# Deeper x staging for the 1x1-conv attention kernel: four staging slots, plain float32 products for the first 128 channels of V, and a reordered tile schedule at the batch boundary

A Trainium2 kernel in raw Bass, reviewed for correctness before it was run.

## The reference

~~~python
import numpy as np
import jax
import jax.numpy as jnp
def _softmax(x, axis=-1):
    return jax.nn.softmax(x, axis=axis)
def _gelu(x):
    return jax.nn.gelu(x, approximate=True)
def _silu(x):
    return jax.nn.silu(x)
def _sigmoid(x):
    return jax.nn.sigmoid(x)
def _layernorm(x, axis=-1, eps=1e-5):
    m = jnp.mean(x, axis=axis, keepdims=True)
    v = jnp.var(x, axis=axis, keepdims=True)
    return (x - m) / jnp.sqrt(v + eps)
def _scatter_add(tgt, idx, src, axis=0):
    return tgt.at[idx].add(src)
def _segment_sum(src, seg, n):
    return jax.ops.segment_sum(src, seg, n)
kernel_name = 'mk_conv_seq_d1_conv_nchw192_8aa788'
def setup_inputs(seed: int = 0):
    np.random.seed(seed)
    _w = jnp.asarray
    def _rec_inputs():
        import jax
        import jax.numpy as jnp
        _gk = jax.random.key(seed)
        x = -0.0001538 + 1 * jax.random.normal(jax.random.fold_in(_gk, 1), (8, 192, 64, 64), jnp.float32)
        return x
    x = _rec_inputs()
    def _L0_conv_setup():
        import jax, jax.numpy as jnp
        import numpy as np
        LATENT = 96
        RDK = LATENT ** 0.5
        key = jax.random.key(seed)
        k1, k2, k3, k4, k5 = jax.random.split(key, 5)
        B, C, H, W = (8, 192, 64, 64)
        x = jax.random.normal(k1, (B, C, H, W), dtype=jnp.float32)
        Wt = jax.random.normal(k2, (3 * LATENT, C), dtype=jnp.float32) * 0.05
        bt = jax.random.normal(k3, (3 * LATENT,), dtype=jnp.float32) * 0.05
        Wd = jax.random.normal(k4, (C, LATENT), dtype=jnp.float32) * 0.05
        bd = jax.random.normal(k5, (C,), dtype=jnp.float32) * 0.05
        return {'x': x, 'Wt': Wt, 'bt': bt, 'Wd': Wd, 'bd': bd}
    _L0_conv_all = _L0_conv_setup()
    _L0_conv_in = {k: v for k, v in _L0_conv_all.items() if k in ('Wt', 'bt', 'Wd', 'bd', )}
    del _L0_conv_all
    return {
        "x": x,
        "L0_conv_Wt": _L0_conv_in["Wt"],
        "L0_conv_bt": _L0_conv_in["bt"],
        "L0_conv_Wd": _L0_conv_in["Wd"],
        "L0_conv_bd": _L0_conv_in["bd"],
    }
def reference(x, L0_conv_Wt, L0_conv_bt, L0_conv_Wd, L0_conv_bd):
    import jax
    import jax.numpy as jnp
    def _L0_conv_ref(x, Wt, bt, Wd, bd):
        import jax, jax.numpy as jnp
        import numpy as np
        LATENT = 96
        RDK = LATENT ** 0.5
        B, C, H, W = x.shape
        N = H * W
        t = jnp.einsum('bchw,oc->bohw', x, Wt) + bt[None, :, None, None]
        Q = t[:, :LATENT]
        V = t[:, LATENT:2 * LATENT]
        K = t[:, 2 * LATENT:]
        Qf = Q.reshape(B, LATENT, N)
        Vf = V.reshape(B, LATENT, N)
        Kf = K.reshape(B, LATENT, N)
        score = jnp.einsum('bcq,bck->bqk', Qf, Kf) / jnp.asarray(RDK, x.dtype)
        index = jax.nn.softmax(score, axis=1)
        out = jnp.einsum('bcq,bqk->bck', Vf, index).reshape(B, LATENT, H, W)
        out = jnp.einsum('bchw,oc->bohw', out, Wd) + bd[None, :, None, None]
        return out + x
    def _gn(v, G=32, eps=1e-5):
        B_, C_, H_, W_ = v.shape
        g = v.reshape(B_, G, C_ // G, H_, W_)
        m = jnp.mean(g, axis=(2, 3, 4), keepdims=True)
        s = jnp.var(g, axis=(2, 3, 4), keepdims=True)
        return ((g - m) / jnp.sqrt(s + eps)).reshape(v.shape)
    def _ln_c(v, eps=1e-6):
        m = jnp.mean(v, axis=1, keepdims=True)
        s = jnp.var(v, axis=1, keepdims=True)
        return (v - m) / jnp.sqrt(s + eps)
    def _ln_t(v, eps=1e-5):
        m = jnp.mean(v, axis=-1, keepdims=True)
        s = jnp.var(v, axis=-1, keepdims=True)
        return (v - m) / jnp.sqrt(s + eps)
    def _to_tokens(v):
        B_, C_, H_, W_ = v.shape
        return v.reshape(B_, C_, H_ * W_).transpose(0, 2, 1)
    def _from_tokens(t, like):
        B_, C_, H_, W_ = like.shape
        return t.transpose(0, 2, 1).reshape(B_, C_, H_, W_)
    x = _L0_conv_ref(x, L0_conv_Wt, L0_conv_bt, L0_conv_Wd, L0_conv_bd)
    return x
_drawn_inputs = setup_inputs
def setup_inputs(seed=0):
    import zlib
    import numpy as np
    out = dict(_drawn_inputs(seed))
    spreads = {}
    factors = {'L0_conv_Wt': 4.226}
    for name, (base, spread) in spreads.items():
        noise = np.random.default_rng([zlib.crc32(name.encode()), seed]).standard_normal(out[name].shape)
        drawn = base * np.exp(spread * noise) if base else spread * noise
        out[name] = jnp.asarray(drawn.astype(out[name].dtype))
    for name, factor in factors.items():
        out[name] = (out[name] * factor).astype(out[name].dtype)
    return out
~~~

## The kernel before

This version passed the check below.

~~~python
from contextlib import ExitStack
import concourse.bass as bass
from concourse import mybir
F32 = mybir.dt.float32
F32R = mybir.dt.float32r
ALU = mybir.AluOpType
ACT = mybir.ActivationFunctionType
AX = mybir.AxisListType
def attention_conv_kernel(nc, x, wt, bt, wd, out):
    B, C, N = x.shape
    L = wd.shape[0] - 1
    W3 = 3 * L
    P = 128
    R = C - P
    HALVES = 2
    CH = C // HALVES
    CHUNK = 512
    CHUNKS = N // CHUNK
    QT = N // P
    KT = CHUNK // P
    QB = N // CHUNK
    MAXES = KT * QB
    VG = 4
    MADE = 3 * QB
    SCALE = float(L) ** -0.5
    RING = 4
    LAG = 2
    STAGES = 2
    XRING = 4
    INVERT_SLOT = 6
    PROJECT_SLOT = [16, 19]
    MAX_IN_SLOT = [[n for n in range(MAXES) if 1 + n * 26 // MAXES == t] for t in range(QT)]
    LAST_PROJECT_SLOT = [16, 17]
    LAST_MAX_IN_SLOT = [[t - 6] if t >= 6 else [] for t in range(QT)]
    TILES = [(kind, i) for i in range(QB - 1) for kind in "kqv"]
    TILES = TILES[:-1] + [("q", QB - 1), ("v", QB - 2), ("v", QB - 1), ("k", QB - 1)]
    TILE_SLOTS = {("k", 0): 3}
    for i in range(QB - 1):
        TILE_SLOTS.setdefault(("k", i), 4 * i + (3 if i == 4 else 2))
        TILE_SLOTS["q", i] = 4 * i + 4
        TILE_SLOTS["v", i] = 4 * i + (6 if i == 3 else 5)
    del TILE_SLOTS["v", QB - 2]
    TILE_IN_SLOT = {t: TILES.index(tile) for tile, t in TILE_SLOTS.items()}
    SPLIT_IN_SLOT = {max(0, 4 * i - 2): i for i in range(QB)}
    IN_SLOTS = len(TILE_IN_SLOT)
    Q_LAST = TILES.index(("q", QB - 1))
    TILE_BANK = []
    for u in range(len(TILES)):
        TILE_BANK.append(0 if u == 0 or TILES[u] == ("v", 3) else 1 - TILE_BANK[-1])
    BEFORE_PROJECT = TILES.index(("k", 3))
    AFTER_PROJECT = TILES.index(("k", 4))
    def tile_before(u):
        return max([w + 1 for w in range(u) if TILE_BANK[w] == TILE_BANK[u]], default=0)
    def last_q(n):
        return TILES.index(("q", n // KT)) + 1
    FIRST_LEFT = QT - 6
    TAIL = [("tile", IN_SLOTS), ("pv", QT - 2), ("max", FIRST_LEFT), ("max", FIRST_LEFT + 1), ("pv", QT - 1),
            ("max", MAXES - 4), ("max", MAXES - 3), ("tile", IN_SLOTS + 1), ("max", MAXES - 2), ("max", MAXES - 1),
            ("tile", IN_SLOTS + 2), ("tile", IN_SLOTS + 3)]
    START = []
    for u, (kind, i) in enumerate(TILES[:IN_SLOTS - 2]):
        START.append(("tile", u))
        if kind == "v":
            START += [("max", n) for n in range(KT * i, KT * i + KT)]
    START += [("tile", IN_SLOTS - 2), ("tile", IN_SLOTS - 1)] + [("max", n) for n in range(KT * (QB - 2), FIRST_LEFT)]
    START += [e for e in TAIL if e[0] != "pv"]
    y_view = out.rearrange("b (h c) n -> b c h n", h=HALVES)
    x_view = x.rearrange("b (h c) n -> b c h n", h=HALVES)
    ctx = ExitStack()
    with ctx:
        def sb(name, shape, dt=F32):
            return ctx.enter_context(nc.sbuf_tensor(name, shape, dt))
        def bank(name):
            return ctx.enter_context(nc.psum_tensor(name, [P, CHUNK], F32))
        def sem(name):
            return ctx.enter_context(nc.semaphore(name))
        x_stage = sb("x_stage", [P, STAGES, 2, CHUNK])
        x_hi = sb("x_hi", [P, XRING, 2, CHUNK], F32R)
        x_lo = sb("x_lo", [P, XRING, 2, CHUNK], F32R)
        wa_hi = sb("wa_hi", [P, W3], F32R)
        wa_lo = sb("wa_lo", [P, W3], F32R)
        wb_mix = sb("wb_mix", [P, W3], F32R)
        wb_bias = sb("wb_bias", [R + 2, W3], F32R)
        bias_lo = sb("bias_lo", [R + 2, W3], F32R)
        wd_hi = sb("wd_hi", [L + 1, C], F32R)
        wd_lo = sb("wd_lo", [L + 1, C], F32R)
        q_hi = sb("q_hi", [L + 1, N], F32R)
        q_lo = sb("q_lo", [L, N], F32R)
        k_hi = sb("k_hi", [L + 1, N], F32R)
        k_lo = sb("k_lo", [L, N], F32R)
        v_hi = sb("v_hi", [P, QT, L + 2], F32R)
        v_lo = sb("v_lo", [P, QT, L + 2], F32R)
        k_max = sb("k_max", [L, KT, P], F32R)
        part_max = sb("part_max", [P, KT, QB])
        neg_max = sb("neg_max", [P, KT], F32R)
        p_hi = sb("p_hi", [P, RING, CHUNK], F32R)
        p_lo = sb("p_lo", [P, RING, CHUNK], F32R)
        acc_sb = sb("acc_sb", [L + 1, CHUNK])
        sums = sb("sums", [P, KT])
        inverse = sb("inverse", [P, KT])
        inverse_row = sb("inverse_row", [1, CHUNK])
        inverse_all = sb("inverse_all", [P, CHUNK])
        att = sb("att", [L + 1, CHUNK])
        att_hi = sb("att_hi", [L + 1, CHUNK], F32R)
        att_lo = sb("att_lo", [L + 1, CHUNK], F32R)
        x_res = sb("x_res", [CH, HALVES, CHUNK])
        y_sb = sb("y_sb", [CH, HALVES, CHUNK])
        wa_in = x_stage[:, 0, 0, 0:W3]
        wb_in = x_stage[:, 0, 1, 0:W3]
        bias_in = x_stage[R:R + 2, 1, 0, 0:W3]
        wd_in = x_stage[0:L + 1, 1, 1, 0:C]
        s_bank = [bank(f"s_bank{i}") for i in range(RING)]
        m_bank = [bank(f"m_bank{i}") for i in range(2)]
        y_bank = bank("y_bank")
        acc_bank = bank("acc_bank")
        tile_banks = [s_bank[RING - 1], y_bank]
        def s_of(t, making):
            return s_bank[t % (RING - 1 if making else RING)][:, :]
        weights_in = sem("weights_in")
        w_hi_done = sem("w_hi_done")
        w_lo_done = sem("w_lo_done")
        bias_moved = sem("bias_moved")
        ones_set = sem("ones_set")
        x_in = [sem(f"x_in{i}") for i in range(STAGES)]
        x_hi_done = sem("x_hi_done")
        x_lo_done = sem("x_lo_done")
        made = sem("made")
        hi_done = sem("hi_done")
        lo_done = sem("lo_done")
        k_copied = sem("k_copied")
        max_made = sem("max_made")
        max_taken = sem("max_taken")
        neg_max_done = sem("neg_max_done")
        max_row_in = sem("max_row_in")
        s_made = sem("s_made")
        p_hi_done = sem("p_hi_done")
        p_done = sem("p_done")
        p_lo_done = sem("p_lo_done")
        pv_done = sem("pv_done")
        acc_out = sem("acc_out")
        sums_in = sem("sums_in")
        inverse_done = sem("inverse_done")
        inverse_row_in = sem("inverse_row_in")
        inverse_spread = sem("inverse_spread")
        att_done = sem("att_done")
        y_made = sem("y_made")
        x_res_in = sem("x_res_in")
        y_done = sem("y_done")
        y_out = sem("y_out")
        def cols(j):
            return bass.ds(j * CHUNK, CHUNK)
        def is_zero(v):
            return isinstance(v, int) and v == 0
        def walk(eng, start, chunk):
            start()
            chunk(0, 0, 0, first=True)
            with eng.Fori(0, B - 1) as b:
                c = b * CHUNKS
                with eng.Fori(1, CHUNKS - 1) as j:
                    chunk(c + j, b, j)
                chunk(c + CHUNKS - 1, b, CHUNKS - 1, making=True)
                chunk(c + CHUNKS, b + 1, 0, first=True)
            c = (B - 1) * CHUNKS
            with eng.Fori(1, CHUNKS - 1) as j:
                chunk(c + j, B - 1, j)
            chunk(c + CHUNKS - 1, B - 1, CHUNKS - 1, final=True)
        def load_x(eng, b, j):
            stage = j % STAGES
            for dst, c0, c1, part in ((slice(0, R), P, C, 1), (slice(R, P), P, C, 1), (slice(0, P), 0, P, 0)):
                eng.dma_start(x_stage[dst, stage, part, :], x[b, c0:c1, cols(j)]).then_inc(x_in[stage], 16)
        block = ctx.enter_context(nc.Block())
        @block.sync
        def _(sp):
            def y_stored(c):
                sp.wait_ge(y_out, 16 * (c + 1))
            def move_max_row(c, j, stored=None):
                sp.wait_ge(neg_max_done, c + 1)
                if stored is not None:
                    y_stored(stored)
                row = k_hi[L:L + 1, cols(j)].rearrange("o (p t) -> o p t", t=KT)
                sp.dma_start(row.bitcast(F32), neg_max[:, :].bitcast(F32)).then_inc(max_row_in, 16)
            def finish(c, b, j):
                sp.dma_start(x_res[:, :, :], x_view[b, :, :, cols(j)]).then_inc(x_res_in, 16)
                sp.wait_ge(acc_out, c + 1)
                sp.dma_start(sums[:, :], acc_sb[0:1, :].rearrange("o (p t) -> o p t", t=KT)).then_inc(sums_in, 16)
                sp.wait_ge(inverse_done, c + 1)
                sp.dma_start(inverse_row[0:1, :].rearrange("o (p t) -> o p t", t=KT), inverse[:, :])\
                    .then_inc(inverse_row_in, 16)
                sp.wait_ge(inverse_row_in, 16 * (c + 1))
                sp.dma_start(inverse_all[:, :], inverse_row[0:1, None, :].to_broadcast([1, P, CHUNK]))\
                    .then_inc(inverse_spread, 16)
                sp.wait_ge(y_done, HALVES * (c + 1))
                sp.dma_start(y_view[b, :, :, cols(j)], y_sb[:, :, :]).then_inc(y_out, 16)
            def start():
                move_max_row(0, 0)
            def chunk(c, b, j, first=False, making=False, final=False):
                if making:
                    sp.wait_ge(x_lo_done, 2 * QB * (b + 1))
                    for i in range(STAGES):
                        load_x(sp, b + 1, i)
                if not first:
                    finish(c - 1, b, j - 1)
                elif not is_zero(c):
                    finish(c - 1, b - 1, CHUNKS - 1)
                if final:
                    y_stored(c - 1)
                else:
                    move_max_row(c + 1, 0 if making else j + 1, None if is_zero(c) else c - 1)
            for src, dst in ((wt[0:P, :], wa_in), (wt[P:C, :], wb_in[0:R, :]), (wt[P:C, :], wb_in[R:P, :]),
                             (bt.to_broadcast([2, W3]), bias_in), (wd, wd_in)):
                sp.dma_start(dst, src).then_inc(weights_in, 16)
            sp.wait_ge(w_lo_done, 4)
            for j in range(STAGES):
                load_x(sp, 0, j)
            sp.dma_start(wb_bias[R + 1:R + 2, :].bitcast(F32), bias_lo[R:R + 1, :].bitcast(F32)).then_inc(bias_moved, 16)
            walk(sp, start, chunk)
            finish(B * CHUNKS - 1, B - 1, CHUNKS - 1)
            y_stored(B * CHUNKS - 1)
        @block.gpsimd
        def _(pool):
            def split_x(b, j):
                pool.wait_ge(x_hi_done, QB * b + j + 1)
                for part, rows in ((0, P), (1, R)):
                    nc.gpsimd.tensor_tensor(x_lo[0:rows, j % XRING, part, :], x_stage[0:rows, j % STAGES, part, :],
                                            x_hi[0:rows, j % XRING, part, :], ALU.subtract).then_inc(x_lo_done, 1)
            def finish(c):
                pool.wait_ge(inverse_spread, 16 * (c + 1))
                for dst in (att, att_hi):
                    nc.gpsimd.tensor_tensor(dst[:, :], acc_sb[:, :], inverse_all[0:L + 1, :], ALU.mult)\
                        .then_inc(att_done, 1)
                pool.wait_ge(att_done, 3 * c + 2)
                nc.gpsimd.tensor_tensor(att_lo[:, :], att[:, :], att_hi[:, :], ALU.subtract).then_inc(att_done, 1)
            def start():
                for j in range(QB):
                    split_x(0, j)
            def chunk(c, b, j, first=False, making=False, final=False):
                if making:
                    for i in range(3):
                        split_x(b + 1, i)
                if not is_zero(c):
                    finish(c - 1)
                if making:
                    for i in range(3, QB):
                        split_x(b + 1, i)
            nc.gpsimd.memset(v_hi[:, :, 0:1].bitcast(F32), 1.0).then_inc(ones_set, 1)
            nc.gpsimd.memset(v_lo[:, :, 0:1].bitcast(F32), 0.0).then_inc(ones_set, 1)
            walk(pool, start, chunk)
            finish(B * CHUNKS - 1)
        @block.tensor
        def _(pe):
            def max_product(c, n):
                if n == 0:
                    pe.wait_ge(k_copied, c + 1)
                if n >= 2:
                    pe.wait_ge(max_taken, MAXES * c + n - 1)
                kt, qb = n % KT, n // KT
                nc.tensor.matmul(m_bank[n % 2][:, :], k_max[:, kt, :], q_hi[0:L, qb * CHUNK:(qb + 1) * CHUNK],
                                 start=True, stop=True).then_inc(max_made, 1)
            def max_product_made(b, n):
                if n % KT == 0:
                    pe.wait_ge(hi_done, MADE * b + last_q(n))
                max_product(CHUNKS * b, n)
            def make_tile(b, u, c=None):
                kind, i = TILES[u]
                if tile_before(u):
                    pe.wait_ge(lo_done, MADE * b + tile_before(u))
                if u == AFTER_PROJECT and c is not None:
                    pe.wait_ge(y_done, HALVES * c)
                pe.wait_ge(x_lo_done, 2 * (QB * b + i + 1))
                r = i % XRING
                dst = tile_banks[TILE_BANK[u]]
                if kind == "v":
                    s = slice(L, 2 * L)
                    for t in range(VG):
                        q = slice(t * P, (t + 1) * P)
                        o = dst[:, t * L:(t + 1) * L]
                        nc.tensor.matmul(o, x_hi[:, r, 0, q], wa_hi[:, s], start=True, stop=False)
                        nc.tensor.matmul(o, x_hi[:, r, 0, q], wa_lo[:, s], start=False, stop=False)
                        nc.tensor.matmul(o, x_lo[:, r, 0, q], wa_hi[:, s], start=False, stop=False)
                        nc.tensor.matmul(o, x_hi[:, r, 1, q], wb_mix[:, s], start=False, stop=False)
                        last = nc.tensor.matmul(o, x_lo[0:R + 2, r, 1, q], wb_bias[:, s], start=False, stop=True)
                else:
                    s = slice(0, L) if kind == "q" else slice(2 * L, 3 * L)
                    o = dst[0:L, :]
                    nc.tensor.matmul(o, wa_hi[:, s], x_hi[:, r, 0, :], start=True, stop=False)
                    nc.tensor.matmul(o, wa_lo[:, s], x_hi[:, r, 0, :], start=False, stop=False)
                    nc.tensor.matmul(o, wa_hi[:, s], x_lo[:, r, 0, :], start=False, stop=False)
                    nc.tensor.matmul(o, wb_mix[:, s], x_hi[:, r, 1, :], start=False, stop=False)
                    last = nc.tensor.matmul(o, wb_bias[:, s], x_lo[0:R + 2, r, 1, :], start=False, stop=True)
                last.then_inc(made, 1)
            def start():
                for what, n in START:
                    if what == "tile":
                        make_tile(0, n)
                    else:
                        max_product_made(0, n)
            def add_pv(c, t):
                pe.wait_ge(p_lo_done, QT * c + t + 1)
                for i, (v, p) in enumerate(((v_hi, p_hi), (v_lo, p_hi), (v_hi, p_lo))):
                    last = nc.tensor.matmul(acc_bank[0:L + 1, :], v[:, t, 0:L + 1], p[:, t % RING, :],
                                            start=(t == 0 and i == 0), stop=(t == QT - 1 and i == 2))
                last.then_inc(pv_done, 1)
            def project(c, h):
                if h == 0:
                    pe.wait_ge(att_done, 3 * (c + 1))
                else:
                    pe.wait_ge(y_done, HALVES * c + h)
                s = slice(h * CH, (h + 1) * CH)
                nc.tensor.matmul(y_bank[0:CH, :], wd_hi[:, s], att_hi[:, :], start=True, stop=False)
                nc.tensor.matmul(y_bank[0:CH, :], wd_lo[:, s], att_hi[:, :], start=False, stop=False)
                nc.tensor.matmul(y_bank[0:CH, :], wd_hi[:, s], att_lo[:, :], start=False, stop=True)\
                    .then_inc(y_made, 1)
            def chunk(c, b, j, first=False, making=False, final=False):
                pe.wait_ge(max_row_in, 16 * (c + 1))
                if first:
                    pe.wait_ge(lo_done, MADE * b + Q_LAST + 1)
                projects = LAST_PROJECT_SLOT if making else PROJECT_SLOT
                for t in range(QT):
                    if first and t == RING - 1:
                        pe.wait_ge(lo_done, MADE * (b + 1))
                    q = slice(t * P, (t + 1) * P)
                    dst = s_of(t, making)
                    nc.tensor.matmul(dst, q_hi[:, q], k_hi[:, cols(j)], start=True, stop=False)
                    nc.tensor.matmul(dst, q_hi[0:L, q], k_lo[:, cols(j)], start=False, stop=False)
                    nc.tensor.matmul(dst, q_lo[:, q], k_hi[0:L, cols(j)], start=False, stop=True).then_inc(s_made, 1)
                    if not making and not final:
                        for n in MAX_IN_SLOT[t]:
                            max_product(c + 1, n)
                    if t in projects and not is_zero(c):
                        if making and t == projects[0]:
                            pe.wait_ge(lo_done, MADE * (b + 1) + BEFORE_PROJECT + 1)
                        project(c - 1, projects.index(t))
                    if t == LAG and not is_zero(c):
                        pe.wait_ge(acc_out, c)
                    if t >= LAG:
                        add_pv(c, t - LAG)
                    elif t == 0 and not first:
                        for w in range(QT - LAG, QT):
                            add_pv(c - 1, w)
                    if making:
                        for n in LAST_MAX_IN_SLOT[t]:
                            max_product_made(b + 1, n)
                        if t in TILE_IN_SLOT:
                            make_tile(b + 1, TILE_IN_SLOT[t], c)
                if making:
                    for what, n in TAIL:
                        if what == "tile":
                            make_tile(b + 1, n)
                        elif what == "pv":
                            add_pv(c, n)
                        else:
                            max_product_made(b + 1, n)
                elif final:
                    for t in range(QT - LAG, QT):
                        add_pv(c, t)
            pe.wait_ge(w_lo_done, 4)
            pe.wait_ge(w_hi_done, 4)
            pe.wait_ge(bias_moved, 16)
            pe.wait_ge(ones_set, 4)
            walk(pe, start, chunk)
            for h in range(HALVES):
                project(B * CHUNKS - 1, h)
        @block.scalar
        def _(act):
            def split_x(b, j):
                if 1 <= j < QB - 1:
                    act.wait_ge(x_lo_done, 2 * (QB * b + j))
                    load_x(act, b, j + 1)
                if j >= XRING:
                    act.wait_ge(made, MADE * b + max(u for u, (_, i) in enumerate(TILES) if i == j - XRING) + 1)
                act.wait_ge(x_in[j % STAGES], 48 * (QB // STAGES * b + j // STAGES + 1))
                nc.scalar.activation(x_hi[:, j % XRING, :, :], x_stage[:, j % STAGES, :, :], ACT.Copy)\
                    .then_inc(x_hi_done, 1)
            def copy_k(c, j):
                src = k_hi[0:L, cols(j)].rearrange("l (p t) -> l t p", t=KT)
                nc.scalar.activation(k_max[:, :, :], src, ACT.Copy).then_inc(k_copied, 1)
            def store_acc(c):
                act.wait_ge(pv_done, QT * (c + 1))
                nc.scalar.activation(acc_sb[:, :], acc_bank[0:L + 1, :], ACT.Copy).then_inc(acc_out, 1)
            def tile_hi(b, u):
                kind, i = TILES[u]
                act.wait_ge(made, MADE * b + u + 1)
                src = tile_banks[TILE_BANK[u]]
                if kind == "v":
                    nc.scalar.activation(v_hi[:, i * VG:(i + 1) * VG, 1:L + 1],
                                         src[:, 0:VG * L].rearrange("p (t l) -> p t l", t=VG), ACT.Copy)\
                        .then_inc(hi_done, 1)
                else:
                    dst = q_hi if kind == "q" else k_hi
                    nc.scalar.activation(dst[0:L, i * CHUNK:(i + 1) * CHUNK], src[0:L, :], ACT.Copy)\
                        .then_inc(hi_done, 1)
                if u == 0:
                    act.wait_ge(hi_done, MADE * b + 1)
                    copy_k(b * CHUNKS, 0)
            def start():
                split_x(0, 0)
                for u, (kind, i) in enumerate(TILES):
                    if kind == "k" and i < QB - 1:
                        split_x(0, i + 1)
                    tile_hi(0, u)
            def chunk(c, b, j, first=False, making=False, final=False):
                if not making and not final:
                    act.wait_ge(hi_done, MADE * (b + 1))
                    act.wait_ge(max_made, MAXES * (c + 1))
                    copy_k(c + 1, j + 1)
                for t in range(QT):
                    s = s_of(t, making)
                    act.wait_ge(s_made, QT * c + t + 1)
                    if t >= RING or not first:
                        act.wait_ge(pv_done, QT * c + t - RING + 1)
                    nc.scalar.activation(p_hi[:, t % RING, :], s, ACT.Exp, scale=SCALE).then_inc(p_hi_done, 1)
                    nc.scalar.activation(s, s, ACT.Exp, scale=SCALE).then_inc(p_done, 1)
                    if t == 0 and not first:
                        store_acc(c - 1)
                    if making:
                        if t in SPLIT_IN_SLOT:
                            split_x(b + 1, SPLIT_IN_SLOT[t])
                        if t in TILE_IN_SLOT:
                            tile_hi(b + 1, TILE_IN_SLOT[t])
                if making:
                    for what, n in TAIL:
                        if what == "tile":
                            tile_hi(b + 1, n)
                        elif what == "pv" and n == QT - 1:
                            store_acc(c)
                elif final:
                    store_acc(c)
            act.wait_ge(weights_in, 80)
            nc.scalar.activation(wa_hi[:, :], wa_in, ACT.Copy).then_inc(w_hi_done, 1)
            nc.scalar.activation(wb_mix[:, :], wb_in, ACT.Copy).then_inc(w_hi_done, 1)
            nc.scalar.activation(wb_bias[0:R, :], wb_in[0:R, :], ACT.Copy)
            nc.scalar.activation(wb_bias[R:R + 2, :], bias_in, ACT.Copy).then_inc(w_hi_done, 1)
            nc.scalar.activation(wd_hi[:, :], wd_in, ACT.Copy).then_inc(w_hi_done, 1)
            walk(act, start, chunk)
        @block.vector
        def _(dve):
            def take_max(c, n):
                dve.wait_ge(max_made, MAXES * c + n + 1)
                kt, qb = n % KT, n // KT
                nc.vector.tensor_reduce(part_max[:, kt, qb:qb + 1], m_bank[n % 2][:, :], axis=AX.X, op=ALU.max)\
                    .then_inc(max_taken, 1)
                if n == MAXES - 1:
                    dve.wait_ge(max_taken, MAXES * (c + 1))
                    if not is_zero(c):
                        dve.wait_ge(max_row_in, 16 * c)
                    nc.vector.tensor_reduce(neg_max[:, :], part_max[:, :, :], axis=AX.X, op=ALU.max, negate=True)\
                        .then_inc(neg_max_done, 1)
            def tile_lo(b, u):
                kind, i = TILES[u]
                dve.wait_ge(hi_done, MADE * b + u + 1)
                src = tile_banks[TILE_BANK[u]]
                if kind == "v":
                    at = (slice(None), slice(i * VG, (i + 1) * VG), slice(1, L + 1))
                    nc.vector.tensor_tensor(v_lo[at], src[:, 0:VG * L].rearrange("p (t l) -> p t l", t=VG),
                                            v_hi[at], ALU.subtract).then_inc(lo_done, 1)
                else:
                    hi, lo = (q_hi, q_lo) if kind == "q" else (k_hi, k_lo)
                    at = (slice(0, L), slice(i * CHUNK, (i + 1) * CHUNK))
                    nc.vector.tensor_tensor(lo[at], src[0:L, :], hi[at], ALU.subtract).then_inc(lo_done, 1)
            def in_order(b, events):
                for what, n in events:
                    if what == "tile":
                        tile_lo(b, n)
                    elif what == "max":
                        take_max(b * CHUNKS, n)
            def start():
                in_order(0, START)
            def invert(c):
                dve.wait_ge(sums_in, 16 * (c + 1))
                nc.vector.reciprocal(inverse[:, :], sums[:, :]).then_inc(inverse_done, 1)
            def add_x(c, h):
                if h == 0:
                    dve.wait_ge(x_res_in, 16 * (c + 1))
                dve.wait_ge(y_made, HALVES * c + h + 1)
                nc.vector.tensor_tensor(y_sb[:, h, :], y_bank[0:CH, :], x_res[:, h, :], ALU.add).then_inc(y_done, 1)
            def chunk(c, b, j, first=False, making=False, final=False):
                projects = LAST_PROJECT_SLOT if making else PROJECT_SLOT
                for t in range(QT):
                    if making:
                        for n in LAST_MAX_IN_SLOT[t]:
                            take_max(c + 1, n)
                    elif not final:
                        for n in MAX_IN_SLOT[t]:
                            take_max(c + 1, n)
                    dve.wait_ge(p_done, QT * c + t + 1)
                    nc.vector.tensor_tensor(p_lo[:, t % RING, :], s_of(t, making), p_hi[:, t % RING, :],
                                            ALU.subtract).then_inc(p_lo_done, 1)
                    if not is_zero(c):
                        if t == INVERT_SLOT:
                            invert(c - 1)
                        if t in projects:
                            add_x(c - 1, projects.index(t))
                    if making and t in TILE_IN_SLOT:
                        tile_lo(b + 1, TILE_IN_SLOT[t])
                if making:
                    in_order(b + 1, TAIL)
            nc.vector.memset(x_lo[R:R + 2, :, 1, :].bitcast(F32), 1.0).then_inc(ones_set, 1)
            nc.vector.memset(q_hi[L:L + 1, :].bitcast(F32), 1.0).then_inc(ones_set, 1)
            dve.wait_ge(w_hi_done, 4)
            nc.vector.tensor_tensor(wa_lo[:, :], wa_in, wa_hi[:, :], ALU.subtract).then_inc(w_lo_done, 1)
            nc.vector.tensor_tensor(wb_mix[R:P, :], wb_in[R:P, :], wb_mix[R:P, :], ALU.subtract).then_inc(w_lo_done, 1)
            nc.vector.tensor_tensor(bias_lo[R:R + 2, :], bias_in, wb_bias[R:R + 2, :], ALU.subtract)\
                .then_inc(w_lo_done, 1)
            nc.vector.tensor_tensor(wd_lo[:, :], wd_in, wd_hi[:, :], ALU.subtract).then_inc(w_lo_done, 1)
            walk(dve, start, chunk)
            invert(B * CHUNKS - 1)
            for h in range(HALVES):
                add_x(B * CHUNKS - 1, h)
def kernel(x, L0_conv_Wt, L0_conv_bt, L0_conv_Wd, L0_conv_bd):
    import numpy as np
    import concourse.bacc as bacc
    from concourse.bass_utils import run_bass_kernel_spmd
    x = np.asarray(x)
    w, bt, wd, bd = (np.asarray(a) for a in (L0_conv_Wt, L0_conv_bt, L0_conv_Wd, L0_conv_bd))
    B, C, H, W = x.shape
    arrays = {
        "x_dram": np.ascontiguousarray(x.reshape(B, C, H * W)),
        "wt_dram": np.ascontiguousarray(w.T),
        "bt_dram": np.ascontiguousarray(bt[None]),
        "wd_dram": np.ascontiguousarray(np.concatenate([bd[None], wd.T])),
    }
    nc = bacc.Bacc("TRN2", target_bir_lowering=False, num_devices=1)
    args = [nc.dram_tensor(n, a.shape, mybir.dt.from_np(a.dtype), kind="ExternalInput").ap() for n, a in arrays.items()]
    out = nc.dram_tensor("out_dram", arrays["x_dram"].shape, mybir.dt.from_np(x.dtype), kind="ExternalOutput").ap()
    attention_conv_kernel(nc, *args, out)
    r = run_bass_kernel_spmd(nc, [arrays], core_ids=[0])
    return r.results[0]["out_dram"].reshape(B, C, H, W)
~~~

## The change

The V projection now multiplies the staged float32 x by the unsplit float32 weights for the first 128 channels. One matmul replaces the three split products over `x_hi`, `x_lo`, `wa_hi` and `wa_lo`. So that x stays in place until its V tile is made, `x_stage` grows to four slots, `wa_in` gets its own buffer, and reloads wait on `made`. The tile slots, the projection slots and the order of the last four tiles are moved to balance the engines in the chunk that prepares the next batch, and the first two x loads start before the weights are split.

~~~diff
--- before.py
+++ after.py
@@ -24,22 +24,22 @@
     MADE = 3 * QB
     SCALE = float(L) ** -0.5
     RING = 4
     LAG = 2
-    STAGES = 2
+    STAGES = 4
     XRING = 4
     INVERT_SLOT = 6
     PROJECT_SLOT = [16, 19]
     MAX_IN_SLOT = [[n for n in range(MAXES) if 1 + n * 26 // MAXES == t] for t in range(QT)]
-    LAST_PROJECT_SLOT = [16, 17]
+    LAST_PROJECT_SLOT = [17, 19]
     LAST_MAX_IN_SLOT = [[t - 6] if t >= 6 else [] for t in range(QT)]
     TILES = [(kind, i) for i in range(QB - 1) for kind in "kqv"]
-    TILES = TILES[:-1] + [("q", QB - 1), ("v", QB - 2), ("v", QB - 1), ("k", QB - 1)]
+    TILES = TILES[:-1] + [("q", QB - 1), ("k", QB - 1), ("v", QB - 2), ("v", QB - 1)]
     TILE_SLOTS = {("k", 0): 3}
     for i in range(QB - 1):
-        TILE_SLOTS.setdefault(("k", i), 4 * i + (3 if i == 4 else 2))
-        TILE_SLOTS["q", i] = 4 * i + 4
-        TILE_SLOTS["v", i] = 4 * i + (6 if i == 3 else 5)
+        TILE_SLOTS.setdefault(("k", i), 4 * i + {4: 4, 5: 3}.get(i, 2))
+        TILE_SLOTS["q", i] = 4 * i + (5 if i == 4 else 4)
+        TILE_SLOTS["v", i] = 4 * i + (6 if i in (3, 4) else 5)
     del TILE_SLOTS["v", QB - 2]
     TILE_IN_SLOT = {t: TILES.index(tile) for tile, t in TILE_SLOTS.items()}
     SPLIT_IN_SLOT = {max(0, 4 * i - 2): i for i in range(QB)}
     IN_SLOTS = len(TILE_IN_SLOT)
@@ -50,8 +50,10 @@
     BEFORE_PROJECT = TILES.index(("k", 3))
     AFTER_PROJECT = TILES.index(("k", 4))
     def tile_before(u):
         return max([w + 1 for w in range(u) if TILE_BANK[w] == TILE_BANK[u]], default=0)
+    def tiles_of(i):
+        return max(u for u, (_, w) in enumerate(TILES) if w == i) + 1
     def last_q(n):
         return TILES.index(("q", n // KT)) + 1
     FIRST_LEFT = QT - 6
     TAIL = [("tile", IN_SLOTS), ("pv", QT - 2), ("max", FIRST_LEFT), ("max", FIRST_LEFT + 1), ("pv", QT - 1),
@@ -76,8 +78,9 @@
             return ctx.enter_context(nc.semaphore(name))
         x_stage = sb("x_stage", [P, STAGES, 2, CHUNK])
         x_hi = sb("x_hi", [P, XRING, 2, CHUNK], F32R)
         x_lo = sb("x_lo", [P, XRING, 2, CHUNK], F32R)
+        wa_in = sb("wa_in", [P, W3])
         wa_hi = sb("wa_hi", [P, W3], F32R)
         wa_lo = sb("wa_lo", [P, W3], F32R)
         wb_mix = sb("wb_mix", [P, W3], F32R)
         wb_bias = sb("wb_bias", [R + 2, W3], F32R)
@@ -104,12 +107,11 @@
         att_hi = sb("att_hi", [L + 1, CHUNK], F32R)
         att_lo = sb("att_lo", [L + 1, CHUNK], F32R)
         x_res = sb("x_res", [CH, HALVES, CHUNK])
         y_sb = sb("y_sb", [CH, HALVES, CHUNK])
-        wa_in = x_stage[:, 0, 0, 0:W3]
-        wb_in = x_stage[:, 0, 1, 0:W3]
-        bias_in = x_stage[R:R + 2, 1, 0, 0:W3]
-        wd_in = x_stage[0:L + 1, 1, 1, 0:C]
+        wb_in = x_stage[:, STAGES - 2, 1, 0:W3]
+        bias_in = x_stage[R:R + 2, STAGES - 1, 0, 0:W3]
+        wd_in = x_stage[0:L + 1, STAGES - 1, 1, 0:C]
         s_bank = [bank(f"s_bank{i}") for i in range(RING)]
         m_bank = [bank(f"m_bank{i}") for i in range(2)]
         y_bank = bank("y_bank")
         acc_bank = bank("acc_bank")
@@ -194,10 +196,10 @@
             def start():
                 move_max_row(0, 0)
             def chunk(c, b, j, first=False, making=False, final=False):
                 if making:
-                    sp.wait_ge(x_lo_done, 2 * QB * (b + 1))
-                    for i in range(STAGES):
+                    sp.wait_ge(made, MADE * (b + 1))
+                    for i in range(2):
                         load_x(sp, b + 1, i)
                 if not first:
                     finish(c - 1, b, j - 1)
                 elif not is_zero(c):
@@ -205,14 +207,14 @@
                 if final:
                     y_stored(c - 1)
                 else:
                     move_max_row(c + 1, 0 if making else j + 1, None if is_zero(c) else c - 1)
-            for src, dst in ((wt[0:P, :], wa_in), (wt[P:C, :], wb_in[0:R, :]), (wt[P:C, :], wb_in[R:P, :]),
+            for src, dst in ((wt[0:P, :], wa_in[:, :]), (wt[P:C, :], wb_in[0:R, :]), (wt[P:C, :], wb_in[R:P, :]),
                              (bt.to_broadcast([2, W3]), bias_in), (wd, wd_in)):
                 sp.dma_start(dst, src).then_inc(weights_in, 16)
+            for j in range(2):
+                load_x(sp, 0, j)
             sp.wait_ge(w_lo_done, 4)
-            for j in range(STAGES):
-                load_x(sp, 0, j)
             sp.dma_start(wb_bias[R + 1:R + 2, :].bitcast(F32), bias_lo[R:R + 1, :].bitcast(F32)).then_inc(bias_moved, 16)
             walk(sp, start, chunk)
             finish(B * CHUNKS - 1, B - 1, CHUNKS - 1)
             y_stored(B * CHUNKS - 1)
@@ -273,11 +275,9 @@
                     s = slice(L, 2 * L)
                     for t in range(VG):
                         q = slice(t * P, (t + 1) * P)
                         o = dst[:, t * L:(t + 1) * L]
-                        nc.tensor.matmul(o, x_hi[:, r, 0, q], wa_hi[:, s], start=True, stop=False)
-                        nc.tensor.matmul(o, x_hi[:, r, 0, q], wa_lo[:, s], start=False, stop=False)
-                        nc.tensor.matmul(o, x_lo[:, r, 0, q], wa_hi[:, s], start=False, stop=False)
+                        nc.tensor.matmul(o, x_stage[:, i % STAGES, 0, q], wa_in[:, s], start=True, stop=False)
                         nc.tensor.matmul(o, x_hi[:, r, 1, q], wb_mix[:, s], start=False, stop=False)
                         last = nc.tensor.matmul(o, x_lo[0:R + 2, r, 1, q], wb_bias[:, s], start=False, stop=True)
                 else:
                     s = slice(0, L) if kind == "q" else slice(2 * L, 3 * L)
@@ -362,13 +362,17 @@
                 project(B * CHUNKS - 1, h)
         @block.scalar
         def _(act):
             def split_x(b, j):
+                if j >= XRING:
+                    act.wait_ge(made, MADE * b + tiles_of(j - XRING))
                 if 1 <= j < QB - 1:
-                    act.wait_ge(x_lo_done, 2 * (QB * b + j))
+                    if j + 1 >= STAGES:
+                        act.wait_ge(made, MADE * b + tiles_of(j + 1 - STAGES))
+                        act.wait_ge(x_lo_done, 2 * (QB * b + j + 2 - STAGES))
+                    elif is_zero(b):
+                        act.wait_ge(w_lo_done, 4)
                     load_x(act, b, j + 1)
-                if j >= XRING:
-                    act.wait_ge(made, MADE * b + max(u for u, (_, i) in enumerate(TILES) if i == j - XRING) + 1)
                 act.wait_ge(x_in[j % STAGES], 48 * (QB // STAGES * b + j // STAGES + 1))
                 nc.scalar.activation(x_hi[:, j % XRING, :, :], x_stage[:, j % STAGES, :, :], ACT.Copy)\
                     .then_inc(x_hi_done, 1)
             def copy_k(c, j):
@@ -425,9 +429,9 @@
                             store_acc(c)
                 elif final:
                     store_acc(c)
             act.wait_ge(weights_in, 80)
-            nc.scalar.activation(wa_hi[:, :], wa_in, ACT.Copy).then_inc(w_hi_done, 1)
+            nc.scalar.activation(wa_hi[:, :], wa_in[:, :], ACT.Copy).then_inc(w_hi_done, 1)
             nc.scalar.activation(wb_mix[:, :], wb_in, ACT.Copy).then_inc(w_hi_done, 1)
             nc.scalar.activation(wb_bias[0:R, :], wb_in[0:R, :], ACT.Copy)
             nc.scalar.activation(wb_bias[R:R + 2, :], bias_in, ACT.Copy).then_inc(w_hi_done, 1)
             nc.scalar.activation(wd_hi[:, :], wd_in, ACT.Copy).then_inc(w_hi_done, 1)
@@ -456,16 +460,14 @@
                 else:
                     hi, lo = (q_hi, q_lo) if kind == "q" else (k_hi, k_lo)
                     at = (slice(0, L), slice(i * CHUNK, (i + 1) * CHUNK))
                     nc.vector.tensor_tensor(lo[at], src[0:L, :], hi[at], ALU.subtract).then_inc(lo_done, 1)
-            def in_order(b, events):
-                for what, n in events:
+            def start():
+                for what, n in START:
                     if what == "tile":
-                        tile_lo(b, n)
+                        tile_lo(0, n)
                     elif what == "max":
-                        take_max(b * CHUNKS, n)
-            def start():
-                in_order(0, START)
+                        take_max(0, n)
             def invert(c):
                 dve.wait_ge(sums_in, 16 * (c + 1))
                 nc.vector.reciprocal(inverse[:, :], sums[:, :]).then_inc(inverse_done, 1)
             def add_x(c, h):
@@ -492,13 +494,17 @@
                             add_x(c - 1, projects.index(t))
                     if making and t in TILE_IN_SLOT:
                         tile_lo(b + 1, TILE_IN_SLOT[t])
                 if making:
-                    in_order(b + 1, TAIL)
+                    tile_lo(b + 1, IN_SLOTS)
+                    for n in range(FIRST_LEFT, MAXES):
+                        take_max(c + 1, n)
+                    for u in range(IN_SLOTS + 1, MADE):
+                        tile_lo(b + 1, u)
             nc.vector.memset(x_lo[R:R + 2, :, 1, :].bitcast(F32), 1.0).then_inc(ones_set, 1)
             nc.vector.memset(q_hi[L:L + 1, :].bitcast(F32), 1.0).then_inc(ones_set, 1)
             dve.wait_ge(w_hi_done, 4)
-            nc.vector.tensor_tensor(wa_lo[:, :], wa_in, wa_hi[:, :], ALU.subtract).then_inc(w_lo_done, 1)
+            nc.vector.tensor_tensor(wa_lo[:, :], wa_in[:, :], wa_hi[:, :], ALU.subtract).then_inc(w_lo_done, 1)
             nc.vector.tensor_tensor(wb_mix[R:P, :], wb_in[R:P, :], wb_mix[R:P, :], ALU.subtract).then_inc(w_lo_done, 1)
             nc.vector.tensor_tensor(bias_lo[R:R + 2, :], bias_in, wb_bias[R:R + 2, :], ALU.subtract)\
                 .then_inc(w_lo_done, 1)
             nc.vector.tensor_tensor(wd_lo[:, :], wd_in, wd_hi[:, :], ALU.subtract).then_inc(w_lo_done, 1)
~~~

## The check

The check is the build for the chip, then a run in the instruction-level simulator with its race detector on. The run must end, and the outputs must be finite and agree with the reference within bounds. The ways it can end:

A. it passes
B. a data race: two accesses to the same memory (SBUF, PSUM or DRAM) that nothing orders, a PSUM bank conflict among them
C. a semaphore race: a wait that different increments can meet, or an increment or clear that is not ordered with a wait and can change what the wait sees
D. deadlock or hang: instructions wait on each other for ever, whether the build finds the cycle, the simulator stops, or the run times out
E. NaN or inf turns up in an output or on the way
F. wrong values: finite, but they differ from the reference by more than the check allows
G. a read of memory that was never written or still holds another tile's data, or an access out of bounds
H. the build refuses the kernel: no space, an operand or instruction that the hardware rules do not allow, or a check of the builder such as low-precision accumulation
I. the chip stops the program with an error

## The review, before the run

**x_stage, the highest risk.** PE is a new reader, through `x_stage[:, i % STAGES, 0, q]`.
- **Read after load:** PE waits on `x_lo_done` for 2(8b+i+1). Pool raises it after `x_hi_done`, and ACT raises that after its `x_in` wait. The chain is transitive.
- **Reload of j=4..7:** `split_x(b, j)` with j≥3 waits on `made` for `tiles_of(j-3)` and on `x_lo_done` for 2(8b+j-2). `tiles_of` gives 3, 6, 9, 12 for blocks 0..3, which is one past v0..v3.
- **Reload of j=0,1:** SP waits for `made` ≥ 24(b+1), which covers v4 and v5 and implies Pool's reads.
- **Reload of j=2,3 in later batches:** there is no explicit wait, because `is_zero(b)` is false. ACT has already run `tile_hi(b, 23)`, which waits for `made` = 24(b+1). v6 and v7 are tiles 22 and 23, so their reads are finished. This place deserves the least trust, since only program order protects it.

**Weights in staging.** `wb_in` lies in slot 2; `bias_in` and `wd_in` lie in slot 3. The early SP loads touch only slots 0 and 1. In batch 0, ACT waits for `w_lo_done` = 4 before loading slots 2 and 3, after every ACT and DVE read of them. `wa_in` is never overwritten, and PE waits for both weight semaphores.

**x_in counts.** Each slot gets two loads of 48 per batch. The wait is 48(2b + j//4 + 1). Each second load follows ACT's wait for the first. The next batch's first load follows `made`. Safe.

**Rings x_hi and x_lo.** Splits j≥4 wait for `tiles_of(j-4)`, as before.

**Tile slots.** The 20 entries are k0=3, q0=4, v0=5, k1=6, q1=8, v1=9, k2=10, q2=12, v2=13, k3=14, q3=16, v3=18, k4=20, q4=21, v4=22, k5=23, q5=24, v5=25, k6=26, q6=28. They follow TILES order.
- Each q_i comes after slot 4i+3, the last score using old q.
- Each v_i is at or after slot 4i+5, and `add_pv` precedes `make_tile` there.
- Max products for q_i start at slot 4i+6. q4 at 21 still precedes max 16 at 22.
- k7 is now tile 21, in the tail after all 32 score matmuls, so old k columns are finished.

**Banks.**
- k3 is tile 9 in `y_bank`, and `project` at 17 waits for its `lo_done`.
- Tiles 10 and 11 use `s_bank[3]`. `project` half 1 at 19 waits for `y_done`.
- k4 at 20 waits for both halves through `pe.wait_ge(y_done, HALVES * c)`.
- Tile 22 in `y_bank` and tile 23 in `s_bank[3]` are drained before slot 3 of the next chunk by the full `lo_done` wait.
- The early start needs 21 tiles, which include every q and k0.

**Deadlock.**
- In the tail, DVE takes lo 20, max 26..31, then lo 21..23. PE makes tile 21 and then max 30 and 31. Tile 21 needs only 20 lows, and those maxes need no low of tile 21. Tiles 22 and 23 need 21 and 22 lows. There is no cycle.
- In the making chunk, splits 3..6 at slots 10, 14, 18, 22 wait for v0..v3, which ACT has already copied at 5, 9, 13, 18.
- In `start`, splits 3..6 come at tiles 6, 9, 12, 15 and need 3, 6, 9, 12 made. All are satisfied.

**Space.** SBUF totals about 183 KiB per partition, under the roughly 208 KiB that the Trainium skill's SBUF page calls usable. PSUM is still eight banks.

**Numerics and operands.** Both operands of the new matmul are float32, [128,128] by [128,96]. It opens the group and two float32r matmuls extend it in fp32 PSUM. The four groups of a V tile run one after another, so their `start=True` flags do no harm. The full float32 product equals what the three split terms approximated; the upper 64 channels and the bias are unchanged. A mixed float32/float32r group is the only new operand pattern, and nothing shown forbids it.

Chances: A 88%, B 4%, C 1%, D 2%, E 0.5%, F 1.5%, G 0.5%, H 2%, I 0.5%.

Forecast: A.

## The result

The version passed the check.

## Which parts matter

Each of these was run through the same check:

- the change without its part at lines 108 to 199 (from `wa_in = x_stage[:, 0, 0, 0:W3]`) of the kernel before: failed with a data race ("RaceCondition: Single-core race (core 0) / WRITE(x_stage) without proper synchronization with prior op WRITE(x_stage) that updates weights_in to 32, but this WRITE only waited on weights_in >= 0. Both are SDMA packets (numbered per (queue, engine) ring, over the whole run, in the order their producers registered them): prior is packets on HWDGE queue of SP (qSPDynamicHW) engines 0,1,2,3,4,5,6,7,8,9,10,11,12,13,14,15 (#1 on engine 0); current is packets on HWDGE queue of SP (qSPDynamicHW) engines 0,1,2,3,4,5,6,7,8,9,10,11,12,13,14,15 (#5 on engine 0): sam")

## Why

**Weights in staging, and the first loads.** SP now issues the first two loads before its wait: `for j in range(2):` stands above `sp.wait_ge(w_lo_done, 4)`. This is safe only because the views moved. `wa_in` has its own tensor, `wb_in` sits in slot `STAGES - 2` = 2, and `bias_in` and `wd_in` sit in slot 3. The early loads write slots 0 and 1.

The run with the part at lines 108 to 199 left out decides this point. With the old views, `wb_in` is `x_stage[:, 0, 1, 0:W3]`, and the first DMA of `load_x` writes `x_stage[0:R, 0, 1, :]`. The detector named a write of x_stage racing the prior write that brings `weights_in` to 32. That is the second weight DMA, into `wb_in[0:R, :]`. The left-out part also held the SP wait on `made` and its `range(2)`, so the run says nothing about those alone.

Slots 2 and 3 are first filled with x by ACT from `split_x(0, 1)` and `split_x(0, 2)`, behind `elif is_zero(b): act.wait_ge(w_lo_done, 4)`. By then DVE has finished its four weight subtractions, which follow all the ACT copies. Dropping that wait would let x land on weights still being read (not run).

**Reload of a slot that PE now reads.** Before the change, only ACT and Pool read x out of x_stage. Now the V matmul reads `x_stage[:, i % STAGES, 0, q]`, so `x_lo_done` alone no longer frees a slot.
- For blocks 4 to 7, ACT waits `MADE * b + tiles_of(j + 1 - STAGES)`. `tiles_of(0..3)` is 3, 6, 9, 12, one past v0 to v3.
- For blocks 0 and 1 of the next batch, SP waits `made` ≥ `MADE * (b + 1)`, which covers v4 and v5.
- For blocks 2 and 3 of a later batch there is no wait beside the load. ACT's `tile_hi` of tile 23 in the previous preparation already waited for all 24 tiles. v6 and v7, the last readers of slots 2 and 3, are tiles 22 and 23.

The old `x_lo_done` wait in SP would cover PE's reads of slots 0 and 1 through a chain: Pool's split of block 7 follows ACT's, and before that one ACT has passed `tile_hi(b, 17)`, which waits for v5. SP's earlier `finish` calls in the same batch wait on `acc_out`, which follows PE's tiles of that batch in PE's program order, so those reads are ordered by that chain too (not run).

**Tile order.** k7 is tile 21 and is made in the tail, after all 32 score matmuls of the chunk that reads `cols(7)`. A slot before 31 would overwrite columns of k still in use (not run). Each q_i slot comes after score 4i+3, and each v_i slot is at least 4i+5, with `add_pv` ahead of `make_tile` in the slot.

**y_bank.** Tile 9 (k3) is drained before `project` at slot 17 through `BEFORE_PROJECT`. k4 at slot 20 waits `pe.wait_ge(y_done, HALVES * c)`.

**Tail order on DVE.** PE runs tile 20, max 26 to 29, tile 21, max 30 and 31, tiles 22 and 23. DVE runs low 20, max 26 to 31, then lows 21 to 23. Tile 21 needs 20 lows, tile 22 needs 21 and tile 23 needs 22, so nothing waits backwards. If DVE took low 22 before max 29, it would wait for tile 22. PE holds that tile behind max 31, which needs max 29 taken, so both would stop (not run).

**Numerics.** One float32 product replaces three split products. Two float32r products then extend the same PSUM group. The build and the check accept this.

**Not settled.** No run isolates the `made` waits, the slot moves, the tail order or the mixed group. The pass shows only that together they hold.

## On a chip

The V group opens with a float32 matmul and continues with float32r matmuls into the same PSUM columns. The pass shows that the build and the simulator accept this, but nothing shown measures such a mixed group on a chip. Whether the deeper staging gains time is also open, since the check judges races and values and not speed.

## The review in hindsight

The forecast was right. The deciding step was to treat PE as a new reader of x_stage and to close each reload with a count: `tiles_of` giving 3, 6, 9, 12, SP's 24(b+1), and the earlier `tile_hi(b, 23)` for blocks 2 and 3.

The line "The early SP loads touch only slots 0 and 1", set beside `wb_in` in slot 2, is the fact that the left-out run confirmed: with the old views the same early load races the weight DMA.

The review put least trust in the reload of blocks 2 and 3, where no wait stands at the load. No run isolates that place, but the chain it gave holds in the code. No real flaw shows in its counts of slots, banks or semaphores.

## What to carry to other kernels

When a load is moved ahead of a wait, list everything that shares its buffer, start-up weights parked there included; the left-out run shows that such an early load races if the parked data stays in its slot. When a change gives a buffer a new reader, recheck every reload of it against that reader's completion, slot by slot and across the batch boundary. The Trainium skill's page on DMA says that DMAs are not ordered by sharing a queue, so two loads into the same bytes need a completion wait between them.
